# A change to a kernel

A Trainium2 kernel in raw Bass. Each change is traced through the code before it is run; then its result is given, and at the end why.

## The inputs

From the reference program:

~~~python
kernel_name = 'mk_lm_tower_d1_tok_ids512_r4_8582a1'
~~~

The reference program's inputs, by name, type and shape:

~~~text
x: int32 [8, 256]
L0_tok_weight: float32 [8000, 128]
L0_attn_Wx: float32 [512, 128]
L0_attn_bx: float32 [512]
L0_attn_Wfx: float32 [512, 128]
L0_attn_bfx: float32 [512]
L0_attn_Wslice: float32 [32, 64]
L0_attn_bslice: float32 [32]
L0_attn_Wq: float32 [64, 64]
L0_attn_Wk: float32 [64, 64]
L0_attn_Wv: float32 [64, 64]
L0_attn_Wout: float32 [128, 512]
L0_attn_bout: float32 [128]
L0_attn_temperature: float32 [1, 8, 1, 1]
L0_ffn_Wq: float32 [512, 128]
L0_ffn_bq: float32 [512]
L0_ffn_ln_g: float32 [64]
L0_ffn_ln_b: float32 [64]
L0_ffn_keys0: float32 [64, 32]
L0_ffn_keys1: float32 [64, 32]
L0_ffn_expert_down: float32 [4096, 128]
L0_ffn_expert_up: float32 [4096, 128]
~~~

## The kernel

This version passes the check below. Parts that the changes do not touch are left out, as marked.

~~~python
import concourse.bass as bass
import concourse.mybir as mybir
from contextlib import ExitStack
def tower_program(nc, ids, tok, wx, wfxT, wsT, bxT, bfx, bslice, attn_wq, attn_wk, attn_wv, woutT, bout,
                  temperature, ffn_wqT, bq, ln_g, ln_b, keys0, keys1, downT, up, out):
    F32, I32 = mybir.dt.float32, mybir.dt.int32
    ALU, ACT, AX = mybir.AluOpType, mybir.ActivationFunctionType, mybir.AxisListType.X
    ds = bass.ds
    P = 128
    TILES = ids.shape[1]
    D = tok.shape[1]
    TPB = 2
    BATCHES = TILES // TPB
    H = temperature.shape[1]
    DH = wsT.shape[0]
    M = wsT.shape[1]
    HM = H * M
    CH = HM // P
    HPC = H // CH
    INNER = H * DH
    PK = keys0.shape[0]
    HALF = keys0.shape[1]
    K = 16
    HS = 2 * H
    E = 2 * PK
    LO = 16
    HI = E // LO
    EPS = 1e-5
    IDX = 7
    UNIT = float(2 ** 23) * 1000 / 1024
    ONE = float(2 ** 23)
    TOP = 2 ** 31 - 2 ** 24
    LEAST = 2.0 ** -126
    RECTS = [(0, 1, 0, 16), (1, 16, 0, 1), (1, 2, 1, 8), (2, 8, 1, 2), (2, 5, 2, 5)]
    NC = sum((a1 - a0) * (b1 - b0) for a0, a1, b0, b1 in RECTS)
    GRP = 4
    NG = P // GRP // 4
    ctx = ExitStack()
    with ctx:
        def sb(name, shape, dt=F32):
            return ctx.enter_context(nc.sbuf_tensor(name, shape, dt))
        def ps(name, shape=(P, 512)):
            return ctx.enter_context(nc.psum_tensor(name, list(shape), F32))
        def sem(name):
            return ctx.enter_context(nc.semaphore(name))
        ident = sb("ident", [P, P])
        ones = sb("ones", [1, P])
        idx_iota = sb("idx_iota", [P, PK], I32)
        lo_iota = sb("lo_iota", [P, LO])
        hi_iota = sb("hi_iota", [P, HI])
        eps_c = sb("eps_c", [P, HS])
        mhalf_c = sb("mhalf_c", [P, HS])
        top_c = sb("top_c", [P, H], I32)
        one_bias = sb("one_bias", [P, 1])
        exp_bias = sb("exp_bias", [P, 1])
        spare = sb("spare", [P, 2])
        ids_sb = sb("ids_sb", [P, TILES], I32)
        wx_sb = sb("wx_sb", [DH, H, D])
        wfxT_sb = sb("wfxT_sb", [D, INNER])
        wsT_sb = sb("wsT_sb", [DH, M])
        bxT_sb = sb("bxT_sb", [DH, H])
        bfx_sb = sb("bfx_sb", [1, INNER])
        bsl_sb = sb("bsl_sb", [1, M])
        aq_sb = sb("aq_sb", [DH, DH])
        ak_sb = sb("ak_sb", [DH, DH])
        av_sb = sb("av_sb", [DH, DH])
        wout_sb = sb("wout_sb", [DH, H, D])
        bout_sb = sb("bout_sb", [1, D])
        temp_sb = sb("temp_sb", [P, H])
        rtemp = sb("rtemp", [P, H])
        lw = sb("lw", [D, HM])
        lb = sb("lb", [1, HM])
        mqk = sb("mqk", [DH, DH])
        vw = sb("vw", [DH, H, D])
        wqT_sb = sb("wqT_sb", [D, H, DH])
        bq_sb = sb("bq_sb", [1, H, DH])
        g_sb = sb("g_sb", [P, DH])
        b_sb = sb("b_sb", [P, DH])
        wmean = sb("wmean", [P, 2, H])
        wqc = sb("wqc", [D, H, DH])
        bqc = sb("bqc", [1, H, DH])
        wqg = sb("wqg", [D, H, DH])
        bqg = sb("bqg", [1, H, DH])
        k_raw = sb("k_raw", [PK, 2, HALF])
        k_sq = sb("k_sq", [PK, 2, HALF])
        k_ss = sb("k_ss", [PK, 2])
        k_rn = sb("k_rn", [PK, 2])
        k_unit = sb("k_unit", [PK, 2, 2, HALF])
        kb = sb("kb", [P, 4, PK])
        downT_sb = sb("downT_sb", [D, E])
        up_sb = sb("up_sb", [E, D])
        h_all = sb("h_all", [P, TILES, D])
        gate = sb("gate", [P, TILES, E])
        a_st = sb("a_st", [P, TPB, 6])
        a_mv = sb("a_mv", [P, TPB, 2])
        a_rs = sb("a_rs", [P, TPB])
        a_x = sb("a_x", [P, TPB, D + 1])
        a_xT = sb("a_xT", [P, TPB, P])
        a_mx = sb("a_mx", [P, TPB * H])
        a_e = sb("a_e", [P, TPB * H, M])
        a_sum = sb("a_sum", [P, TPB * H])
        a_rsum = sb("a_rsum", [P, TPB * H])
        a_sw = sb("a_sw", [P, TPB, HM])
        a_swT = sb("a_swT", [P, CH, TPB * P])
        a_den = sb("a_den", [P, CH])
        a_rden = sb("a_rden", [P, CH])
        a_sn = sb("a_sn", [P, CH, D + 1])
        a_snT = sb("a_snT", [P, HM])
        a_nnT = sb("a_nnT", [1, HM])
        a_stT = sb("a_stT", [DH, HM])
        a_uT = sb("a_uT", [DH, HM])
        a_sv = sb("a_sv", [P, CH, D])
        a_smx = sb("a_smx", [P, CH])
# ... lines 114 to 134 left out
        q_n = sb("q_n", [P, HS, HALF])
        q_nT = sb("q_nT", [P, 4, P])
        y = [sb(f"y{k}", [P, HS * PK], I32) for k in range(2)]
        key = sb("key", [P, HS, PK])
        keym = sb("keym", [P, HS, PK])
        best = [sb(f"best{k}", [P, HS, K]) for k in range(2)]
        base = [sb(f"base{k}", [P, HS], I32) for k in range(2)]
        based = sb("based", [P, H], I32)
        rel = sb("rel", [P, HS, K], I32)
        cand = sb("cand", [P, H, NC], I32)
        candc = sb("candc", [P, H, NC])
        candm = sb("candm", [P, H, NC])
        win = sb("win", [P, H, K])
        valb = sb("valb", [P, H * K], I32)
        hlb = sb("hlb", [P, 2, H * K], I32)
        wexp = [sb(f"wexp{k}", [P, H, K]) for k in range(2)]
        hl = [sb(f"hl{k}", [P, 2, H * K]) for k in range(2)]
# ... lines 152 to 164 left out
        pM = ps("pM")
        pQ = ps("pQ")
        pS = ps("pS", [P, 1024])
        pT = ps("pT")
        loaded = sem("loaded"); ids_in = sem("ids_in"); gathered0 = sem("gathered0"); gathered = sem("gathered")
        pc = sem("pc"); setup_v = sem("setup_v"); setup_p = sem("setup_p"); setup_t = sem("setup_t")
        setup_a = sem("setup_a")
        A = {n: sem("a_" + n + "_done") for n in (
            "st", "mv", "t", "rs", "x", "xTp", "xT", "lg", "mx", "sub", "exp", "sum", "rsum", "sw", "s", "swTp", "swT",
            "den", "rden", "sn", "snTp", "snT", "stp", "stT", "up", "uT", "scp", "smx", "ssub", "sexp", "ssum",
            "srs", "at", "atT", "pp", "p", "op", "h2")}
        F = {n: sem("f_" + n + "_done") for n in (
            "st", "mv", "t", "rs", "x2", "x2Tp", "x2T", "q", "inner", "sq", "gate", "ss", "t1", "t2", "rq", "qr", "q1",
            "sq2", "ss2", "t3", "rn", "qn", "qnTp", "qnT", "sc", "y")}
        S = {n: sem("s_" + n + "_done") for n in (
            "key", "first", "mask", "second", "base", "based", "rel", "cand", "clamp", "wfirst", "wmask", "wsecond",
            "dec", "wexp", "hl", "wsum", "wrec", "wn", "t3p", "t3", "ohl", "ohh", "ohw", "sctp", "sct",
            "act", "actTp", "actT", "mix", "res")}
        spilled = sem("spilled")
        wacc_in = [sem(f"wacc_in{k}") for k in range(2)]
        stored = [sem(f"stored{k}") for k in range(2)]
        LOADS = [(wx_sb[:, :, :], wx.rearrange("(h d) i -> d h i", d=DH)), (wsT_sb[:, :], wsT), (bxT_sb[:, :], bxT),
                 (bsl_sb[:, :], bslice), (temp_sb[:, :], temperature.partition_broadcast(P)),
                 (aq_sb[:, :], attn_wq), (ak_sb[:, :], attn_wk), (av_sb[:, :], attn_wv),
                 (wout_sb[:, :, :], woutT.rearrange("(h i) o -> i h o", i=DH)), (wfxT_sb[:, :], wfxT),
                 (bfx_sb[:, :], bfx), (bout_sb[:, :], bout),
                 (wqT_sb[:, :, :], ffn_wqT.rearrange("p (h d) -> p h d", d=DH)),
                 (bq_sb[:, :, :], bq.rearrange("p (h d) -> p h d", d=DH)),
                 (g_sb[:, :], ln_g.partition_broadcast(P)), (b_sb[:, :], ln_b.partition_broadcast(P)),
                 (k_raw[:, 0, :], keys0), (k_raw[:, 1, :], keys1), (downT_sb[:, :], downT), (up_sb[:, :], up[0:E, :])]
        ALL_LOADED = 16 * len(LOADS)
        FIRST, LAST = -1, BATCHES + 1
        LOOP0, LOOP1 = 3, BATCHES - 1
        def by_group(row):
            return row.rearrange("p (g n) -> p n g", g=GRP).unsqueeze(2).broadcast_to([P, P // GRP, HI, GRP])
        def stages(i, k):
            if i is None:
                return True, True, True, True, True, True
            t = [2 * i + k - n for n in range(5)]
            return (i + 1 < BATCHES, *[0 <= x < TILES for x in t])
        scratch = [nc.dram_tensor(f"scratch{k}", [P, E], F32, kind="Internal").ap() for k in range(2)]
        block = ctx.enter_context(nc.Block())
        @block.sync
        def _(sp):
            sp.dma_start(ids_sb[:, :], ids).then_inc(ids_in, 16)
            for dst, src in LOADS:
                sp.dma_start(dst, src).then_inc(loaded, 16)
            def slot(i, k, on):
                _, _, _, _, sc_on, mix_on = on
                t3_, t4 = 2 * i + k - 3, 2 * i + k - 4
                if mix_on:
                    sp.wait_ge(S["res"], t4 + 1)
                    sp.dma_start(out[ds(t4 * P, P), :], res[k][:, :]).then_inc(stored[k], 16)
                if sc_on:
                    kk = 1 - k
                    sp.wait_ge(S["sct"], t3_ + 1)
                    sp.wait_ge(S["act"], max(t3_ - 1, 0) if isinstance(t3_, int) else t3_ - 1)
                    for g in range(GRP):
                        sp.dma_start(
                            scratch[kk].rearrange("(g c j) (h l) -> g (j h) c l", g=GRP, c=NG, l=LO)[g],
                            sct[g:P:GRP, :, g * LO:(g + 1) * LO]).then_inc(spilled, 16)
                    sp.wait_ge(spilled, 16 * GRP * (t3_ + 1))
                    sp.dma_start(wacc[kk][:, :], scratch[kk]).then_inc(wacc_in[kk], 16)
            for i in range(FIRST, LOOP0):
                for k in range(2):
                    slot(i, k, stages(i, k))
            with sp.Fori(LOOP0, LOOP1) as i:
                for k in range(2):
                    slot(i, k, stages(None, k))
            for i in range(LOOP1, LAST + 1):
                for k in range(2):
                    slot(i, k, stages(i, k))
            for k in range(2):
                sp.wait_ge(stored[k], 16 * (TILES // 2))
        @block.gpsimd
        def _(gp):
            G = nc.gpsimd
# ... lines 242 to 246 left out
            for t in range(TILES):
                G.indirect_dma_start(h_all[:, t, :], None, tok[:, :],
                                     bass.IndirectOffsetOnAxis(ap=ids_sb[:, t:t + 1], axis=0)).then_inc(
                                         gathered0 if t < TPB else gathered, 16)
                if t == TPB - 1:
                    G.iota(idx_iota[:, :], [[1, PK]], 0, 0)
# ... lines 253 to 257 left out
                    gp.wait_ge(pc, 3)
                    gp.wait_ge(setup_v, 1)
                    G.tensor_tensor(k_rn[:, :], k_ss[:, :], mhalf_c[0:PK, 0:2], ALU.pow).then_inc(setup_p, 1)
            def slot(i, k, on):
                att, q_on, _, pair_on, sc_on, mix_on = on
                b = i + 1
                t0, t2, t3_, t4 = 2 * i + k, 2 * i + k - 2, 2 * i + k - 3, 2 * i + k - 4
                if mix_on:
                    gp.wait_ge(wacc_in[k], 16 * (i - 1))
                    gp.wait_ge(F["gate"], i - 1)
                    gp.wait_ge(S["actTp"], t4)
                    G.tensor_tensor(act[:, :], wacc[k][:, :], gate[:, ds(t4, 1), :], ALU.mult).then_inc(S["act"], 1)
                if q_on:
                    gp.wait_ge(F["mv"], t0 + 1)
# ... lines 272 to 279 left out
                if pair_on:
# ... lines 281 to 283 left out
                    gp.wait_ge(S["base"], t2 + 1)
                    G.tensor_tensor(based[:, :], bs[:, :, 1], top_c[:, :], ALU.subtract).then_inc(S["based"], 1)
                    G.tensor_tensor(rl[:, :, 0, :], bt[:, :, 0, :],
                                    bs[:, :, 0:1].broadcast_to([P, H, K]), ALU.subtract)
                    gp.wait_ge(S["based"], t2 + 1)
                    G.tensor_tensor(rl[:, :, 1, :], bt[:, :, 1, :],
                                    based[:, :].unsqueeze(2).broadcast_to([P, H, K]), ALU.subtract
                                    ).then_inc(S["rel"], 1)
                    gp.wait_ge(S["rel"], t2 + 1)
                    gp.wait_ge(S["clamp"], t2)
                    at = 0
                    for n, (a0, a1, b0, b1) in enumerate(RECTS):
                        na, nb = a1 - a0, b1 - b0
                        o = cand[:, :, at:at + na * nb].rearrange("p h (a b) -> p h a b", b=nb)
                        ins = G.tensor_tensor(
                            o, rl[:, :, 0, a0:a1].unsqueeze(3).broadcast_to([P, H, na, nb]),
                            rl[:, :, 1, b0:b1].unsqueeze(2).broadcast_to([P, H, na, nb]), ALU.add)
                        at += na * nb
                    ins.then_inc(S["cand"], 1)
                if sc_on:
# ... lines 304 to 307 left out
                    G.tensor_tensor(wn[:, :, :], wexp[kk][:, :, :],
                                    wrec[:, :].unsqueeze(2).broadcast_to([P, H, K]), ALU.mult).then_inc(S["wn"], 1)
                if q_on:
                    gp.wait_ge(pc, 3)
                    gp.wait_ge(F["ss"], t0 + 1)
                    G.tensor_scalar(q_t[:, :], q_ss[:, :], 1.0 / DH, EPS, ALU.mult, ALU.add).then_inc(F["t1"], 1)
                    gp.wait_ge(F["t1"], t0 + 1)
                    G.tensor_tensor(q_rs[:, :], q_t[:, :], mhalf_c[:, 0:H], ALU.pow).then_inc(F["rq"], 1)
                    gp.wait_ge(F["qr"], t0 + 1)
                    G.tensor_tensor(q_1[:, :, :], q_r[:, :, :], b_sb[:, :].unsqueeze(1).broadcast_to([P, H, DH]),
                                    ALU.add).then_inc(F["q1"], 1)
                if att and k == 0:
                    gp.wait_ge(A["rsum"], b + 1)
                    G.tensor_tensor(a_sw[:, :, :].rearrange("p t (h m) -> p (t h) m", m=M), a_e[:, :, :],
                                    a_rsum[:, :].unsqueeze(2).broadcast_to([P, TPB * H, M]),
                                    ALU.mult).then_inc(A["sw"], 1)
                if sc_on:
                    gp.wait_ge(S["ohh"], t3_ + 1)
                    gp.wait_ge(S["sctp"], t3_)
                    G.tensor_tensor(ohw[:, :, :, :], ohh[:, :, :, :], by_group(t3[:, 0, :]), ALU.mult).then_inc(S["ohw"], 1)
                if q_on:
                    gp.wait_ge(F["ss2"], t0 + 1)
                    G.tensor_tensor(q_rn[:, :], q_ss2[:, :], mhalf_c[:, :], ALU.pow).then_inc(F["rn"], 1)
                    gp.wait_ge(F["rn"], t0 + 1)
                    G.tensor_tensor(q_n[:, :, :], q_1[:, :, :].rearrange("p h (s d) -> p (h s) d", d=HALF),
                                    q_rn[:, :].unsqueeze(2).broadcast_to([P, HS, HALF]),
                                    ALU.mult).then_inc(F["qn"], 1)
            for i in range(FIRST, LOOP0):
                for k in range(2):
                    slot(i, k, stages(i, k))
            with gp.Fori(LOOP0, LOOP1) as i:
                for k in range(2):
                    slot(i, k, stages(None, k))
            for i in range(LOOP1, LAST + 1):
                for k in range(2):
                    slot(i, k, stages(i, k))
        @block.vector
        def _(dv):
            V = nc.vector
            V.memset(ones[:, :], 1.0)
            V.memset(one_bias[:, :], ONE)
            V.memset(exp_bias[:, :], -float(TOP >> IDX) / UNIT)
            V.memset(kb[:, :, :], 0.0)
            for k in range(TPB):
                V.memset(a_x[:, k, D:D + 1], 1.0)
            dv.wait_ge(loaded, ALL_LOADED)
            V.tensor_tensor(k_sq[:, :, :], k_raw[:, :, :], k_raw[:, :, :], ALU.mult).then_inc(setup_t, 1)
            dv.wait_ge(setup_t, 1)
            V.tensor_reduce(k_rn[:, :], k_sq[:, :, :], AX, ALU.add).then_inc(setup_t, 1)
            dv.wait_ge(setup_t, 2)
            V.tensor_scalar(k_ss[:, :], k_rn[:, :], 1e-24, None, ALU.max).then_inc(setup_v, 1)
            V.reciprocal(rtemp[:, :], temp_sb[:, :])
            V.tensor_reduce(wmean[:, 0, :], wqT_sb[:, :, :], AX, ALU.add)
            V.tensor_reduce(wmean[0:1, 1, :], bq_sb[:, :, :], AX, ALU.add).then_inc(setup_t, 1)
            dv.wait_ge(setup_t, 3)
            V.tensor_scalar(wmean[:, 0, :], wmean[:, 0, :], 1.0 / DH, None, ALU.mult)
            V.tensor_scalar(wmean[0:1, 1, :], wmean[0:1, 1, :], 1.0 / DH, None, ALU.mult).then_inc(setup_t, 1)
            dv.wait_ge(setup_t, 4)
            V.tensor_tensor(wqc[:, :, :], wqT_sb[:, :, :], wmean[:, 0, :].unsqueeze(2).broadcast_to([D, H, DH]),
                            ALU.subtract)
            V.tensor_tensor(bqc[:, :, :], bq_sb[:, :, :], wmean[0:1, 1, :].unsqueeze(2).broadcast_to([1, H, DH]),
                            ALU.subtract).then_inc(setup_t, 1)
            dv.wait_ge(setup_t, 5)
            V.tensor_tensor(wqg[:, :, :], wqc[:, :, :], g_sb[:, :].unsqueeze(1).broadcast_to([D, H, DH]), ALU.mult)
            V.tensor_tensor(bqg[:, :, :], bqc[:, :, :], g_sb[0:1, :].unsqueeze(1).broadcast_to([1, H, DH]),
                            ALU.mult)
            dv.wait_ge(setup_p, 1)
            for s in range(2):
                for r in range(2):
                    V.tensor_scalar(k_unit[:, r, s, :], k_raw[:, s, :], k_rn[:, s:s + 1], None,
                                    ALU.mult).then_inc(setup_v, 1)
            dv.wait_ge(setup_a, 1)
            V.tensor_tensor(lw[:, :].rearrange("p (h m) -> p h m", m=M),
                            pA[:, 0:HM].rearrange("p (h m) -> p h m", m=M),
                            rtemp[:, :].unsqueeze(2).broadcast_to([D, H, M]), ALU.mult)
            V.tensor_tensor(lb[:, :].rearrange("p (h m) -> p h m", m=M),
                            pB[0:1, 0:HM].rearrange("p (h m) -> p h m", m=M),
                            rtemp[0:1, :].unsqueeze(2).broadcast_to([1, H, M]), ALU.mult)
            V.tensor_copy(mqk[:, :], pC[0:DH, 0:DH])
            for n in range(2):
                V.tensor_copy(vw[:, 4 * n:4 * n + 4, :], pS[0:DH, 512 * n:512 * n + 512].rearrange(
                    "p (h o) -> p h o", o=D))
            for n in range(4):
                last = V.tensor_copy(kb[32 * n:32 * n + 32, n, :], pQ[32 * n:32 * n + 32, 0:PK])
            last.then_inc(setup_v, 1)
            def att_stats(b):
                dv.wait_ge(gathered0, 16 * TPB)
                if not isinstance(b, int) or b > 0:
                    dv.wait_ge(gathered, 16 * (TILES - TPB))
                for k in range(TPB):
                    last = V.bn_stats(a_st[:, k, :], h_all[:, ds(b * TPB + k, 1), :])
                last.then_inc(A["st"], 1)
                dv.wait_ge(A["st"], b + 1)
                V.memset(spare[:, 0:1], 0.0)
                for k in range(TPB):
                    last = V.bn_aggr(a_mv[:, k, :], a_st[:, k, :])
                last.then_inc(A["mv"], 1)
            def att_norm(b):
                dv.wait_ge(A["rs"], b + 1)
                for k in range(TPB):
                    last = V.tensor_scalar(a_x[:, k, 0:D], h_all[:, ds(b * TPB + k, 1), :].squeeze(1), a_mv[:, k, 0:1],
                                           a_rs[:, k:k + 1], ALU.subtract, ALU.mult)
                last.then_inc(A["x"], 1)
            lg = pB[:, :].rearrange("p (g m) -> p g m", m=M)
            def att_max(b):
                dv.wait_ge(A["lg"], b + 1)
                V.tensor_reduce(a_mx[:, :], lg, AX, ALU.max).then_inc(A["mx"], 1)
            def att_sub(b):
                dv.wait_ge(A["mx"], b + 1)
                V.tensor_tensor(a_e[:, :, :], lg, a_mx[:, :].unsqueeze(2).broadcast_to([P, TPB * H, M]),
                                ALU.subtract).then_inc(A["sub"], 1)
            def att_sum(b):
                dv.wait_ge(A["exp"], b + 1)
                V.tensor_reduce(a_sum[:, :], a_e[:, :, :], AX, ALU.add).then_inc(A["sum"], 1)
            def att_rsum(b):
                dv.wait_ge(A["sum"], b + 1)
                V.reciprocal(a_rsum[:, :], a_sum[:, :]).then_inc(A["rsum"], 1)
            sl = pC[:, 0:CH * (D + 1)].rearrange("p (c d) -> p c d", d=D + 1)
            def att_token(b):
                dv.wait_ge(A["s"], b + 1)
                V.tensor_scalar(a_den[:, :], sl[:, :, D], EPS, None, ALU.add).then_inc(A["den"], 1)
                dv.wait_ge(A["den"], b + 1)
                V.reciprocal(a_rden[:, :], a_den[:, :]).then_inc(A["rden"], 1)
                dv.wait_ge(A["rden"], b + 1)
                V.tensor_tensor(a_sn[:, :, :], sl, a_rden[:, :].unsqueeze(2).broadcast_to([P, CH, D + 1]),
                                ALU.mult).then_inc(A["sn"], 1)
            scp = pA[:, 256:256 + CH * M].rearrange("p (c m) -> p c m", m=M)
            def att_smax(b):
                dv.wait_ge(A["scp"], b + 1)
                V.tensor_reduce(a_smx[:, :], scp, AX, ALU.max).then_inc(A["smx"], 1)
                dv.wait_ge(A["smx"], b + 1)
                V.tensor_tensor(a_se[:, :, :], scp, a_smx[:, :].unsqueeze(2).broadcast_to([P, CH, M]),
                                ALU.subtract).then_inc(A["ssub"], 1)
            def att_ssum(b):
                dv.wait_ge(A["sexp"], b + 1)
                V.tensor_reduce(a_ssum[:, :], a_se[:, :, :], AX, ALU.add).then_inc(A["ssum"], 1)
                dv.wait_ge(A["ssum"], b + 1)
                V.reciprocal(a_srs[:, :], a_ssum[:, :]).then_inc(A["srs"], 1)
            def att_probs(b):
                dv.wait_ge(A["srs"], b + 1)
                V.tensor_tensor(a_at[:, :, :], a_se[:, :, :], a_srs[:, :].unsqueeze(2).broadcast_to([P, CH, M]),
                                ALU.mult).then_inc(A["at"], 1)
                dv.wait_ge(A["at"], b + 1)
                V.transpose(a_atT[:, :, :].rearrange("p c m -> p (c m)"),
                            a_at[:, :, :].rearrange("p c m -> p (c m)")).then_inc(A["atT"], 1)
            def att_residual(b):
                dv.wait_ge(A["op"], b + 1)
                hb = h_all[:, ds(b * TPB, TPB), :]
                V.tensor_tensor(hb, pB[:, 0:TPB * D].rearrange("p (t d) -> p t d", d=D), hb,
                                ALU.add).then_inc(A["h2"], 1)
            def slot(i, k, on):
# ... lines 459 to 480 left out
                if q_on:
                    dv.wait_ge(F["rs"], t0 + 1)
                    V.tensor_scalar(x2[k][:, :], h_all[:, ds(t0, 1), :].squeeze(1), l_mv[k][:, 0:1], l_rs[k][:, :],
                                    ALU.subtract, ALU.mult).then_inc(F["x2"], 1)
                if sc_on:
                    dv.wait_ge(S["wsum"], t3_ + 1)
# ... lines 487 to 489 left out
                if list_on:
                    dv.wait_ge(setup_v, 6)
                    dv.wait_ge(S["key"], t1 + 1)
                    for l in range(HS // 2):
# ... lines 494 to 510 left out
                if pair_on:
                    dv.wait_ge(S["cand"], t2 + 1)
                    V.tensor_scalar(candc[:, :, :], cand[:, :, :].bitcast(F32), LEAST, None,
                                    ALU.max).then_inc(S["clamp"], 1)
                    dv.wait_ge(setup_v, 6)
                    dv.wait_ge(S["clamp"], t2 + 1)
                    for h in range(H):
                        last = V.max(win[:, h, 0:8], candc[:, h, :])
                    last.then_inc(S["wfirst"], 1)
                if q_on:
                    dv.wait_ge(F["rq"], t0 + 1)
                    V.tensor_tensor(q_r[:, :, :], pS[:, 0:INNER].rearrange("p (h d) -> p h d", d=DH),
                                    q_rs[:, :].unsqueeze(2).broadcast_to([P, H, DH]), ALU.mult).then_inc(F["qr"], 1)
                if sc_on:
                    dv.wait_ge(S["t3"], t3_ + 1)
# ... lines 526 to 556 left out
                if pair_on:
                    dv.wait_ge(S["wfirst"], t2 + 1)
                    for h in range(H):
                        last = V.scalar_tensor_tensor(candm[:, h, :], candc[:, h, :], win[:, h, 7:8],
                                                      candc[:, h, :], ALU.is_lt, ALU.mult)
                        if h == 1 and q_on:
                            dv.wait_ge(F["t3"], t0 + 1)
# ... lines 564 to 568 left out
                if list_on:
                    dv.wait_ge(setup_v, 6)
                    dv.wait_ge(S["mask"], t1 + 1)
                    for l in range(HS):
                        last = V.max(best[kk][:, l, 8:16], keym[:, l, :])
                    last.then_inc(S["second"], 1)
                if pair_on:
                    dv.wait_ge(setup_v, 6)
                    dv.wait_ge(S["wmask"], t2 + 1)
                    for h in range(H):
# ... lines 579 to 582 left out
                if list_on:
                    dv.wait_ge(S["second"], t1 + 1)
                    V.tensor_scalar(
                        base[kk][:, :], best[kk][:, :, 0].bitcast(I32), -2 ** IDX, None,
                        ALU.bitwise_and).then_inc(S["base"], 1)
                if pair_on:
                    wi = win[:, :, :].bitcast(I32).rearrange("p h n -> p (h n)")
                    dv.wait_ge(S["wsecond"], t2 + 1)
                    V.tensor_scalar(valb[:, :], wi, IDX, None, ALU.logical_shift_right)
# ... lines 592 to 595 left out
            for i in range(FIRST, LOOP0):
                for k in range(2):
                    slot(i, k, stages(i, k))
            with dv.Fori(LOOP0, LOOP1) as i:
                for k in range(2):
                    slot(i, k, stages(None, k))
            for i in range(LOOP1, LAST + 1):
                for k in range(2):
                    slot(i, k, stages(i, k))
        @block.tensor
        def _(pe):
            T = nc.tensor
            def row_bias(o, row, n):
                return T.matmul(o, ones[0:1, 0:n], row, start=False, stop=True)
            pe.wait_ge(loaded, ALL_LOADED)
            pe.wait_ge(setup_v, 1)
            for h in range(H):
                T.matmul(pA[:, h * M:(h + 1) * M], wx_sb[:, h, :], wsT_sb[:, :], start=True, stop=True)
            for h in range(H):
                o = pB[0:1, h * M:(h + 1) * M]
                T.matmul(o, bxT_sb[:, h:h + 1], wsT_sb[:, :], start=True, stop=False)
                T.matmul(o, ones[0:1, 0:1], bsl_sb[:, :], start=False, stop=True)
            T.matmul(pC[0:DH, 0:DH], aq_sb[:, :], ak_sb[:, :], start=True, stop=True)
            for n in range(2):
                T.matmul(pS[0:DH, 512 * n:512 * n + 512], av_sb[:, :], wout_sb[:, 4 * n:4 * n + 4, :],
                         start=True, stop=True)
            pe.wait_ge(setup_v, 5)
            pe.wait_ge(pc, 2)
            T.transpose(pQ[:, 0:PK], k_unit[:, :, :, :].rearrange("p r s d -> p (r s d)"),
                        ident[0:PK, 0:PK]).then_inc(setup_a, 1)
            pe.wait_ge(setup_v, 6)
            def att_xT(b):
                pe.wait_ge(A["x"], b + 1)
                for k in range(TPB):
                    last = T.transpose(pA[:, k * P:(k + 1) * P], a_x[:, k, 0:D], ident[:, :])
                last.then_inc(A["xTp"], 1)
            def att_logits(b):
                pe.wait_ge(A["xT"], b + 1)
                for k in range(TPB):
                    o = pB[:, k * HM:(k + 1) * HM]
                    T.matmul(o, a_xT[:, k, :], lw[:, :], start=True, stop=False)
                    last = row_bias(o, lb[:, :], P)
                last.then_inc(A["lg"], 1)
            def att_slice(b):
                pe.wait_ge(A["sw"], b + 1)
                for c in range(CH):
                    for k in range(TPB):
                        last = T.matmul(pC[:, c * (D + 1):(c + 1) * (D + 1)], a_sw[:, k, c * P:(c + 1) * P],
                                        a_x[:, k, :], start=(k == 0), stop=(k == TPB - 1))
                last.then_inc(A["s"], 1)
                for c in range(CH):
                    for k in range(TPB):
                        last = T.transpose(pB[:, (c * TPB + k) * P:(c * TPB + k + 1) * P],
                                           a_sw[:, k, c * P:(c + 1) * P], ident[:, :])
                last.then_inc(A["swTp"], 1)
            def att_snT(b):
                pe.wait_ge(A["sn"], b + 1)
                for c in range(CH):
                    T.transpose(pA[:, c * P:(c + 1) * P], a_sn[:, c, 0:D], ident[:, :])
                    last = T.matmul(pA[0:1, 256 + c * P:256 + (c + 1) * P], a_sn[:, c, D:D + 1], ident[:, :],
                                    start=True, stop=True)
                last.then_inc(A["snTp"], 1)
            def att_st(b):
                pe.wait_ge(setup_v, 6)
                pe.wait_ge(A["snT"], b + 1)
                for h in range(H):
                    o = pC[0:DH, h * M:(h + 1) * M]
                    T.matmul(o, wfxT_sb[:, h * DH:(h + 1) * DH], a_snT[:, h * M:(h + 1) * M], start=True, stop=False)
                    last = T.matmul(o, bfx_sb[0:1, h * DH:(h + 1) * DH], a_nnT[0:1, h * M:(h + 1) * M],
                                    start=False, stop=True)
                last.then_inc(A["stp"], 1)
            def att_uv(b):
                pe.wait_ge(setup_v, 6)
                pe.wait_ge(A["stT"], b + 1)
                T.matmul(pC[0:DH, 256:512], mqk[:, :], a_stT[:, :], start=True, stop=True)
                for h in range(H):
                    c, j = divmod(h, HPC)
                    last = T.matmul(pA[32 * j:32 * j + 32, c * D:(c + 1) * D], a_stT[:, h * M:(h + 1) * M],
                                    vw[:, h, :], start=True, stop=True)
                last.then_inc(A["up"], 1)
            def att_scores(b):
                pe.wait_ge(setup_v, 6)
                pe.wait_ge(A["uT"], b + 1)
                for h in range(H):
                    c, j = divmod(h, HPC)
                    last = T.matmul(pA[32 * j:32 * j + 32, 256 + c * M:256 + (c + 1) * M],
                                    a_uT[:, h * M:(h + 1) * M], a_stT[:, h * M:(h + 1) * M], start=True, stop=True)
                last.then_inc(A["scp"], 1)
            def att_mix(b):
                pe.wait_ge(setup_v, 6)
                pe.wait_ge(A["atT"], b + 1)
                for h in range(H):
                    c, j = divmod(h, HPC)
                    last = T.matmul(pC[32 * j:32 * j + 32, c * D:(c + 1) * D], a_atT[32 * j:32 * j + 32, c, :],
                                    a_sv[32 * j:32 * j + 32, c, :], start=True, stop=True)
                last.then_inc(A["pp"], 1)
            def att_out(b):
                pe.wait_ge(A["p"], b + 1)
                for k in range(TPB):
                    o = pB[:, k * D:(k + 1) * D]
                    for c in range(CH):
                        T.matmul(o, a_swT[:, c, k * P:(k + 1) * P], a_p[:, c, :], start=(c == 0), stop=False)
                    last = row_bias(o, bout_sb[:, :], P)
                last.then_inc(A["op"], 1)
            def slot(i, k, on):
                att, q_on, _, _, sc_on, mix_on = on
                b = i + 1
                t0, t3_, t4 = 2 * i + k, 2 * i + k - 3, 2 * i + k - 4
                if mix_on:
                    pe.wait_ge(S["act"], t4 + 1)
                    T.transpose(pT[:, 384:512], act[:, :], ident[:, :]).then_inc(S["actTp"], 1)
                if q_on:
                    if k == 0:
                        pe.wait_ge(F["gate"], i)
                    pe.wait_ge(F["x2"], t0 + 1)
                    T.transpose(pM[:, 0:P], x2[k][:, :], ident[:, :]).then_inc(F["x2Tp"], 1)
                if att and k == 0:
                    att_xT(b)
                if mix_on:
                    pe.wait_ge(S["actT"], t4 + 1)
                    T.matmul(pT[:, 384:512], actT[:, :], up_sb[:, :], start=True, stop=True).then_inc(S["mix"], 1)
                if q_on:
                    pe.wait_ge(F["x2T"], t0 + 1)
                    T.matmul(pQ[:, :], x2T[k][:, :], wqc[:, :, :], start=True, stop=False)
                    row_bias(pQ[:, :], bqc[:, :, :], P)
                    pe.wait_ge(F["y"], t0)
                    T.matmul(pS[:, 0:INNER], x2T[k][:, :], wqg[:, :, :], start=True, stop=False)
                    row_bias(pS[:, 0:INNER], bqg[:, :, :], P).then_inc(F["q"], 1)
                    T.matmul(pM[:, P + k * P:2 * P + k * P], x2T[k][:, :], downT_sb[:, :],
                             start=True, stop=True).then_inc(F["inner"], 1)
                if att and k == 0:
                    att_logits(b)
                if sc_on:
                    pe.wait_ge(S["wn"], t3_ + 1)
                    pe.wait_ge(S["hl"], t3_ + 1)
                    pe.wait_ge(S["sct"], t3_)
                    pe.wait_ge(S["res"], t4 + 1 if mix_on else 0)
                    T.transpose(pT[:, 0:P], wn[:, :, :].rearrange("p h n -> p (h n)"), ident[:, :])
                    for n in range(2):
                        last = T.transpose(pT[:, (n + 1) * P:(n + 2) * P], hl[1 - k][:, n, :], ident[:, :])
                    last.then_inc(S["t3p"], 1)
                if att and k == 0:
                    att_slice(b)
                    att_snT(b) if not (q_on or sc_on) else None
                if att and k == 1:
                    att_st(b)
                    att_uv(b)
                    att_scores(b)
                if q_on:
                    pe.wait_ge(F["qn"], t0 + 1)
                    for c in range(4):
                        last = T.transpose(pQ[:, c * P:(c + 1) * P],
                                           q_n[:, 4 * c:4 * c + 4, :].rearrange("p l d -> p (l d)"), ident[:, :])
                    last.then_inc(F["qnTp"], 1)
                if sc_on:
                    pe.wait_ge(S["ohw"], t3_ + 1)
                    pe.wait_ge(S["ohl"], t3_ + 1)
                    for c in range(NG):
                        for j in range(4):
                            first = c * 4 + j
                            last = T.matmul(pT[32 * j:32 * j + 32, c * GRP * LO:(c + 1) * GRP * LO],
                                            ohw[:, first, :, :].rearrange("p h g -> p (h g)"),
                                            ohl[:, first:P:P // GRP, :], start=True, stop=True)
                    last.then_inc(S["sctp"], 1)
                if q_on:
                    pe.wait_ge(F["qnT"], t0 + 1)
                    for c in range(4):
                        last = T.matmul(pS[:, c * 256:(c + 1) * 256], q_nT[:, c, :], kb[:, :, :],
                                        start=True, stop=True)
                    last.then_inc(F["sc"], 1)
                if att and k == 0 and (q_on or sc_on):
                    att_snT(b)
                if att and k == 1:
                    att_mix(b)
                    att_out(b)
            for i in range(FIRST, LOOP0):
                for k in range(2):
                    slot(i, k, stages(i, k))
            with pe.Fori(LOOP0, LOOP1) as i:
                for k in range(2):
                    slot(i, k, stages(None, k))
# ... lines 777 to 780 left out
        def _(ac):
            C = nc.scalar
            def copy(o, i_):
                return C.activation(o, i_, ACT.Copy)
            def att_xT(b):
                ac.wait_ge(A["xTp"], b + 1)
                copy(a_xT[:, :, :].rearrange("p t n -> p (t n)"), pA[:, 0:TPB * P]).then_inc(A["xT"], 1)
            def att_exp(b):
                ac.wait_ge(A["sub"], b + 1)
                C.activation(a_e[:, :, :], a_e[:, :, :], ACT.Exp).then_inc(A["exp"], 1)
            def att_swT(b):
                ac.wait_ge(A["swTp"], b + 1)
                copy(a_swT[:, :, :].rearrange("p c n -> p (c n)"), pB[:, :]).then_inc(A["swT"], 1)
            def att_snT(b):
                ac.wait_ge(A["snTp"], b + 1)
                copy(a_snT[:, :], pA[:, 0:HM])
                copy(a_nnT[:, :], pA[0:1, 256:256 + HM]).then_inc(A["snT"], 1)
            def att_stT(b):
                ac.wait_ge(A["stp"], b + 1)
                copy(a_stT[:, :], pC[0:DH, 0:HM]).then_inc(A["stT"], 1)
            def att_uT(b):
                ac.wait_ge(A["up"], b + 1)
                copy(a_uT[:, :], pC[0:DH, 256:512])
                copy(a_sv[:, :, :].rearrange("p c d -> p (c d)"), pA[:, 0:CH * D]).then_inc(A["uT"], 1)
            def att_sexp(b):
                ac.wait_ge(A["ssub"], b + 1)
                C.activation(a_se[:, :, :], a_se[:, :, :], ACT.Exp, scale=DH ** -0.5).then_inc(A["sexp"], 1)
            def att_p(b):
                ac.wait_ge(A["pp"], b + 1)
                copy(a_p[:, :, :].rearrange("p c d -> p (c d)"), pC[:, 0:CH * D]).then_inc(A["p"], 1)
            def slot(i, k, on):
# ... lines 812 to 848 left out
                if q_on:
                    ac.wait_ge(F["qnTp"], t0 + 1)
                    copy(q_nT[:, :, :].rearrange("p c t -> p (c t)"), pQ[:, :]).then_inc(F["qnT"], 1)
                if sc_on:
                    ac.wait_ge(S["sctp"], t3_ + 1)
# ... lines 854 to 880 left out
def kernel(**inputs):
# ... lines 882 to 887 left out
    B, N = x.shape
    D = a["L0_tok_weight"].shape[1]
    P, DH, PK = 128, a["L0_attn_Wslice"].shape[1], a["L0_ffn_keys0"].shape[0]
# ... lines 891 to 902 left out
    for name, v in arrays:
        v = np.ascontiguousarray(v)
        feed[name + "_dram"] = v
        args.append(nc.dram_tensor(name + "_dram", v.shape, mb.dt.from_np(v.dtype), kind="ExternalInput").ap())
    args.append(nc.dram_tensor("out_dram", (B * N, D), mb.dt.float32, kind="ExternalOutput").ap())
# ... lines 908 to 911 left out
~~~

## The check

Each version is built for the chip and then run in the instruction-level simulator with its race detector on. The run must end, and the outputs must be finite and agree with the reference within bounds. A version can fail by a data race, a semaphore race, a deadlock, NaN or inf, wrong values, a read of memory that it has not written, or a refusal by the build. The simulator fills memory that was never written with NaN and refuses most reads of bytes that still belong to an earlier tile.

## Change 1, to the kernel above

~~~diff
--- before.py
+++ after.py
@@ -3,7 +3,7 @@
 from contextlib import ExitStack
 def tower_program(nc, ids, tok, wx, wfxT, wsT, bxT, bfx, bslice, attn_wq, attn_wk, attn_wv, woutT, bout,
                   temperature, ffn_wqT, bq, ln_g, ln_b, keys0, keys1, downT, up, out):
-    F32, I32 = mybir.dt.float32, mybir.dt.int32
+    F32, I32, BF16 = mybir.dt.float32, mybir.dt.int32, mybir.dt.bfloat16
     ALU, ACT, AX = mybir.AluOpType, mybir.ActivationFunctionType, mybir.AxisListType.X
     ds = bass.ds
     P = 128
@@ -35,6 +35,8 @@
     NC = sum((a1 - a0) * (b1 - b0) for a0, a1, b0, b1 in RECTS)
     GRP = 4
     NG = P // GRP // 4
+    BQC, BQG, BLG, BOUT = 0, INNER, 2 * INNER, 2 * INNER + HM
+    ROWS = BOUT + D
     ctx = ExitStack()
     with ctx:
         def sb(name, shape, dt=F32):
@@ -44,7 +46,11 @@
         def sem(name):
             return ctx.enter_context(nc.semaphore(name))
         ident = sb("ident", [P, P])
-        ones = sb("ones", [1, P])
+        ones = sb("ones", [1, 1])
+        pick = sb("pick", [96, P], BF16)
+        rows = sb("rows", [1, ROWS])
+        rest = sb("rest", [1, 2, ROWS])
+        parts = sb("parts", [96, ROWS], BF16)
         idx_iota = sb("idx_iota", [P, PK], I32)
         lo_iota = sb("lo_iota", [P, LO])
         hi_iota = sb("hi_iota", [P, HI])
@@ -65,11 +71,9 @@
         ak_sb = sb("ak_sb", [DH, DH])
         av_sb = sb("av_sb", [DH, DH])
         wout_sb = sb("wout_sb", [DH, H, D])
-        bout_sb = sb("bout_sb", [1, D])
         temp_sb = sb("temp_sb", [P, H])
         rtemp = sb("rtemp", [P, H])
         lw = sb("lw", [D, HM])
-        lb = sb("lb", [1, HM])
         mqk = sb("mqk", [DH, DH])
         vw = sb("vw", [DH, H, D])
         wqT_sb = sb("wqT_sb", [D, H, DH])
@@ -78,15 +82,13 @@
         b_sb = sb("b_sb", [P, DH])
         wmean = sb("wmean", [P, 2, H])
         wqc = sb("wqc", [D, H, DH])
-        bqc = sb("bqc", [1, H, DH])
         wqg = sb("wqg", [D, H, DH])
-        bqg = sb("bqg", [1, H, DH])
         k_raw = sb("k_raw", [PK, 2, HALF])
         k_sq = sb("k_sq", [PK, 2, HALF])
         k_ss = sb("k_ss", [PK, 2])
         k_rn = sb("k_rn", [PK, 2])
         k_unit = sb("k_unit", [PK, 2, 2, HALF])
-        kb = sb("kb", [P, 4, PK])
+        kb = sb("kb", [P, PK])
         downT_sb = sb("downT_sb", [D, E])
         up_sb = sb("up_sb", [E, D])
         h_all = sb("h_all", [P, TILES, D])
@@ -187,7 +189,7 @@
                  (bsl_sb[:, :], bslice), (temp_sb[:, :], temperature.partition_broadcast(P)),
                  (aq_sb[:, :], attn_wq), (ak_sb[:, :], attn_wk), (av_sb[:, :], attn_wv),
                  (wout_sb[:, :, :], woutT.rearrange("(h i) o -> i h o", i=DH)), (wfxT_sb[:, :], wfxT),
-                 (bfx_sb[:, :], bfx), (bout_sb[:, :], bout),
+                 (bfx_sb[:, :], bfx), (rows[:, BOUT:ROWS], bout),
                  (wqT_sb[:, :, :], ffn_wqT.rearrange("p (h d) -> p h d", d=DH)),
                  (bq_sb[:, :, :], bq.rearrange("p (h d) -> p h d", d=DH)),
                  (g_sb[:, :], ln_g.partition_broadcast(P)), (b_sb[:, :], ln_b.partition_broadcast(P)),
@@ -344,10 +346,14 @@
         @block.vector
         def _(dv):
             V = nc.vector
+            bqc = rows[:, BQC:BQC + INNER].rearrange("p (h d) -> p h d", d=DH)
+            bqg = rows[:, BQG:BQG + INNER].rearrange("p (h d) -> p h d", d=DH)
+            brow = rows[:, BLG:BLG + HM].rearrange("p (h m) -> p h m", m=M)
             V.memset(ones[:, :], 1.0)
+            V.memset(pick[:, :], 0.0)
+            V.memset(parts[:, :], 0.0)
             V.memset(one_bias[:, :], ONE)
             V.memset(exp_bias[:, :], -float(TOP >> IDX) / UNIT)
-            V.memset(kb[:, :, :], 0.0)
             for k in range(TPB):
                 V.memset(a_x[:, k, D:D + 1], 1.0)
             dv.wait_ge(loaded, ALL_LOADED)
@@ -365,11 +371,11 @@
             dv.wait_ge(setup_t, 4)
             V.tensor_tensor(wqc[:, :, :], wqT_sb[:, :, :], wmean[:, 0, :].unsqueeze(2).broadcast_to([D, H, DH]),
                             ALU.subtract)
-            V.tensor_tensor(bqc[:, :, :], bq_sb[:, :, :], wmean[0:1, 1, :].unsqueeze(2).broadcast_to([1, H, DH]),
+            V.tensor_tensor(bqc, bq_sb[:, :, :], wmean[0:1, 1, :].unsqueeze(2).broadcast_to([1, H, DH]),
                             ALU.subtract).then_inc(setup_t, 1)
             dv.wait_ge(setup_t, 5)
             V.tensor_tensor(wqg[:, :, :], wqc[:, :, :], g_sb[:, :].unsqueeze(1).broadcast_to([D, H, DH]), ALU.mult)
-            V.tensor_tensor(bqg[:, :, :], bqc[:, :, :], g_sb[0:1, :].unsqueeze(1).broadcast_to([1, H, DH]),
+            V.tensor_tensor(bqg, bqc, g_sb[0:1, :].unsqueeze(1).broadcast_to([1, H, DH]),
                             ALU.mult)
             dv.wait_ge(setup_p, 1)
             for s in range(2):
@@ -380,16 +386,24 @@
             V.tensor_tensor(lw[:, :].rearrange("p (h m) -> p h m", m=M),
                             pA[:, 0:HM].rearrange("p (h m) -> p h m", m=M),
                             rtemp[:, :].unsqueeze(2).broadcast_to([D, H, M]), ALU.mult)
-            V.tensor_tensor(lb[:, :].rearrange("p (h m) -> p h m", m=M),
+            V.tensor_tensor(brow,
                             pB[0:1, 0:HM].rearrange("p (h m) -> p h m", m=M),
-                            rtemp[0:1, :].unsqueeze(2).broadcast_to([1, H, M]), ALU.mult)
+                            rtemp[0:1, :].unsqueeze(2).broadcast_to([1, H, M]), ALU.mult).then_inc(setup_t, 1)
+            dv.wait_ge(setup_t, 6)
+            for n in range(3):
+                V.memset(pick[32 * n:32 * n + 1, :], 1.0)
+                left = rows[:, :] if n == 0 else rest[:, n - 1, :]
+                V.tensor_copy(parts[32 * n:32 * n + 1, :], left).then_inc(setup_t, 1)
+                if n < 2:
+                    dv.wait_ge(setup_t, 7 + 2 * n)
+                    V.tensor_tensor(rest[:, n, :], left, parts[32 * n:32 * n + 1, :],
+                                    ALU.subtract).then_inc(setup_t, 1)
+                    dv.wait_ge(setup_t, 8 + 2 * n)
             V.tensor_copy(mqk[:, :], pC[0:DH, 0:DH])
             for n in range(2):
                 V.tensor_copy(vw[:, 4 * n:4 * n + 4, :], pS[0:DH, 512 * n:512 * n + 512].rearrange(
                     "p (h o) -> p h o", o=D))
-            for n in range(4):
-                last = V.tensor_copy(kb[32 * n:32 * n + 32, n, :], pQ[32 * n:32 * n + 32, 0:PK])
-            last.then_inc(setup_v, 1)
+            V.tensor_copy(kb[:, :], pQ[:, 0:PK]).then_inc(setup_v, 1)
             def att_stats(b):
                 dv.wait_ge(gathered0, 16 * TPB)
                 if not isinstance(b, int) or b > 0:
@@ -605,8 +619,8 @@
         @block.tensor
         def _(pe):
             T = nc.tensor
-            def row_bias(o, row, n):
-                return T.matmul(o, ones[0:1, 0:n], row, start=False, stop=True)
+            def row_bias(o, at, n):
+                return T.matmul(o, pick[:, :], parts[:, at:at + n], start=False, stop=True)
             pe.wait_ge(loaded, ALL_LOADED)
             pe.wait_ge(setup_v, 1)
             for h in range(H):
@@ -634,7 +648,7 @@
                 for k in range(TPB):
                     o = pB[:, k * HM:(k + 1) * HM]
                     T.matmul(o, a_xT[:, k, :], lw[:, :], start=True, stop=False)
-                    last = row_bias(o, lb[:, :], P)
+                    last = row_bias(o, BLG, HM)
                 last.then_inc(A["lg"], 1)
             def att_slice(b):
                 pe.wait_ge(A["sw"], b + 1)
@@ -695,7 +709,7 @@
                     o = pB[:, k * D:(k + 1) * D]
                     for c in range(CH):
                         T.matmul(o, a_swT[:, c, k * P:(k + 1) * P], a_p[:, c, :], start=(c == 0), stop=False)
-                    last = row_bias(o, bout_sb[:, :], P)
+                    last = row_bias(o, BOUT, D)
                 last.then_inc(A["op"], 1)
             def slot(i, k, on):
                 att, q_on, _, _, sc_on, mix_on = on
@@ -717,10 +731,10 @@
                 if q_on:
                     pe.wait_ge(F["x2T"], t0 + 1)
                     T.matmul(pQ[:, :], x2T[k][:, :], wqc[:, :, :], start=True, stop=False)
-                    row_bias(pQ[:, :], bqc[:, :, :], P)
+                    row_bias(pQ[:, :], BQC, INNER)
                     pe.wait_ge(F["y"], t0)
                     T.matmul(pS[:, 0:INNER], x2T[k][:, :], wqg[:, :, :], start=True, stop=False)
-                    row_bias(pS[:, 0:INNER], bqg[:, :, :], P).then_inc(F["q"], 1)
+                    row_bias(pS[:, 0:INNER], BQG, INNER).then_inc(F["q"], 1)
                     T.matmul(pM[:, P + k * P:2 * P + k * P], x2T[k][:, :], downT_sb[:, :],
                              start=True, stop=True).then_inc(F["inner"], 1)
                 if att and k == 0:
@@ -759,9 +773,11 @@
                     last.then_inc(S["sctp"], 1)
                 if q_on:
                     pe.wait_ge(F["qnT"], t0 + 1)
-                    for c in range(4):
-                        last = T.matmul(pS[:, c * 256:(c + 1) * 256], q_nT[:, c, :], kb[:, :, :],
-                                        start=True, stop=True)
+                    for c in (0, 2, 1, 3):
+                        for n in range(4):
+                            l = 4 * c + n
+                            last = T.matmul(pS[:, l * PK:(l + 1) * PK], q_nT[32 * n:32 * n + 32, c, :],
+                                            kb[32 * n:32 * n + 32, :], start=True, stop=True)
                     last.then_inc(F["sc"], 1)
                 if att and k == 0 and (q_on or sc_on):
                     att_snT(b)
~~~

### Trace

1. Hunks in order.
 - `BF16` and the offsets `BQC, BQG, BLG, BOUT`, `ROWS` are added.
 - `ones` shrinks to [1,1]. New SBUF tensors are `pick` [96,P] bf16, `rows` [1,ROWS], `rest` [1,2,ROWS] and `parts` [96,ROWS] bf16.
 - `bout_sb`, `lb`, `bqc` and `bqg` leave SBUF, and `kb` becomes [P,PK].
 - The `bout` load lands in `rows[:, BOUT:ROWS]`.
 - Vector setup gets memsets of `pick` and `parts`, views into `rows`, a three-step split with `setup_t` counts 6 to 11, and one `kb` copy.
 - `row_bias` becomes a bf16 matmul over 96 partitions, with four call sites changed (banks of pB, pQ, pS).
 - The score matmuls go from 4 with K=128 to 16 with K=32, into `pS`.

2. Sizes. H is 8, from `vw` written as 4 heads twice. HM is 256, since `a_uT` sits at `pC[0:DH, 256:512]` and two HM groups fill pB; so M = 32. The old score matmul wrote 256 columns from `kb[:, :, :]`, so PK = 64. Four lists times HALF fill 128 partitions, so HALF = 32, DH = 64 and INNER = 512. D is 128, so ROWS = 1024 + 256 + 128 = 1408. The SBUF total cannot be formed, because some allocations are left out. Growth is about 13 KiB per partition.

3. Does every part of `rows` have a writer before the split? BOUT..ROWS comes by DMA, covered by `dv.wait_ge(loaded, ALL_LOADED)`; the LOADS count is unchanged. `bqc` fills 0..511 and increments `setup_t` to 5. `bqg` fills 512..1023 behind `dv.wait_ge(setup_t, 5)`. `brow` fills 1024..1279 and increments to 6. Vector is a strict FIFO, and `dv.wait_ge(setup_t, 6)` follows the last of these writers. Nothing in `rows` is unwritten.

4. The split counts. n=0: the copy to `parts[0:1]` raises `setup_t` to 7, wait 7, the subtract into `rest[:, 0, :]` raises it to 8, wait 8. n=1: copy 9, wait 9 (7+2), subtract 10, wait 10. n=2: copy 11, no wait. All increments come from Vector, each wait equals the running total, so no wait can be met by a different increment. The earlier zero memsets of `pick` and `parts` are separated from the later row writes by these waits.

5. Is the subtract at n=1 legal? Its inputs are `left = rest[:, 0, :]` at partition 0 and `parts[32:33, :]` at partition 32, both in SBUF. The Trainium skill's VectorE page says the compiler back end refuses a `tensor_tensor` whose SBUF inputs start on different partitions (NCC_IBIR297), and that on the chip such an instruction can hang with a later one unless there is a wait on it. The hang half closes with `dv.wait_ge(setup_t, 8 + 2 * n)`, value 10, immediately after it. The refusal half stays possible: it depends on whether the build applies that back-end check, which the printed code does not show.

6. Are the bias operands written before PE reads them? The last `parts` copy precedes `V.tensor_copy(kb[:, :], pQ[:, 0:PK]).then_inc(setup_v, 1)` on Vector. `setup_v` is 1 after `k_ss`, 5 after four `k_unit` writes, 6 after `kb`. PE has `pe.wait_ge(setup_v, 6)` before its slots. Rows 1..31, 33..63 and 65..95 of both operands are zero from the memsets. Closed.

7. Are the biases accurate? Three bf16 terms of 8 significant bits each recover close to the full fp32 row. `pick` has ones at partitions 0, 32 and 64, so each output row gets the sum of the three terms, accumulated in fp32 PSUM with `start=False` after a matmul that set the same columns. Both operands are bf16. The widths 512, 256 and 128 fit one bank. No wrong value here.

8. Is `ones` at [1,1] still enough? The printed remaining use is `ones[0:1, 0:1]` in the setup of pB. It is.

9. Does the score layout survive? `pQ` holds the transpose of `p (r s d)`, so partitions 32n..32n+31 carry group n = 2r + s. The old code placed group n in column block n of a block-diagonal `kb`; the new `kb[32 * n:32 * n + 32, :]` is the same block. Column start `l*PK` with l = 4c+n equals c*256 + n*64, as before. The values agree.

10. PSUM use of the 16 score matmuls. `pS` is 1024 fp32 wide: columns 0..511 in one bank, 512..1023 in the next. c=0 writes columns 0, 64, 128 and 192 of the first bank. Then c=2 writes 512..767 of the second bank, c=1 writes 256..511 of the first, c=3 writes 768..1023 of the second. The c order alternates banks only after every four matmuls.

11. Inside one c, the four matmuls take operands at partitions 0, 32, 64 and 96, with K=32. The tile rows are therefore 0, 32, 64 and 96: four different row tiles. Each writes all 128 partitions of the same bank. Does anything keep them apart? There is no wait or semaphore between them; only `last.then_inc(F["sc"], 1)` follows the sixteenth.

12. Does PE issue order suffice? The skill's TensorE page says matmuls in distinct row groups run concurrently, starting about 4 ns apart, though they start and end in order. Its PSUM page says different row tiles cannot access one PSUM bank at the same time, that software must synchronise them, and that such writes to one bank and quadrant raise a collision at four or more fp32 columns. Here each writes 64 columns. For c=0, n=0 against n=1, the quadrants are all four and the bank is the same, so the rule is broken. Disjoint columns 0..63 and 64..127 do not help, because the rule goes by bank and quadrant.

13. Does the older `att_mix` share this pattern? It uses row tile j but writes `pC[32 * j:32 * j + 32, ...]`, so different row tiles go to different quadrants. Its case is different and closes. The old score matmul had K=128, a single row tile, so this conflict is new with the change.

14. Other ordering on `pS` and `pQ`. The scores follow `pe.wait_ge(F["qnT"], t0 + 1)`, and `qn` depends, through `q_1`, on the Vector read of the earlier `pS` contents (`F["qr"]`). The single `F["sc"]` increment still occurs once per slot, so the counts are unchanged. Readers of the scores lie in left-out lines of `slot`.

15. Weighing. Counts, values and first writers close. Two faults remain. The n=1 subtract with inputs on partitions 0 and 32 could be refused at build, if the back-end check is applied. The unsynchronised row tiles writing one bank of `pS` occur in every q slot, on every schedule. The second is the firmer fault, since nothing in the code orders those writes beyond issue order. The forecast is a PSUM bank conflict among the score matmuls. A build refusal is the next possibility, and a pass is possible if the check does not model row-tile concurrency.

Verdict before the run: it fails with a data race (chance of passing: 36 in 100).

### Result

The version failed with a data race.

~~~text
PsumBankConflict: PSUM bank conflict (core 0): PE WRITE(pS) and the earlier PE WRITE(pS) both use PSUM bank 5, partitions 0-31, and nothing orders them: the earlier instruction is PE instruction #118 and engine PE is only synchronized with PE instructions through #117. PSUM collision: two Tensor Engine matmuls from different row tiles (stationary operands at SBUF partitions 0 and 32, tiling mode 32x128) write the same PSUM bank quadrant (partitions 0-127 and 0-127) without ordering. The PE array runs different row tiles of one tiling mode concurrently; on trn2 this is NRT error 1004 (PSUM_COLLISION) at 4 or more fp32 columns per matmul and silently wrong sums at 1-2 columns.
Prior Instruction I-2373 :  PE Matmult wait:S[f_qnT_done]>=1 out=[dt.float32@pS_set:[[1024, 128], [1, 64]]] in=[dt.float32@kb_set:[[64, 32], [1, 64]], dt.float32@q_nT_set:[[512, 32], [1, 128]]] start_tensor_calc=True stop_tensor_calc=True tile_size=(32, 128) tile_position=(0, 0) 
Current Instruction I-2374 :  PE Matmult out=[dt.float32@pS_set+64:[[1024, 128], [1, 64]]] in=[dt.float32@kb_set+2048:[[64, 32], [1, 64]], dt.float32@q_nT_set+16384:[[512, 32], [1, 128]]] start_tensor_calc=True stop_tensor_calc=True tile_size=(32, 128) tile_position=(32, 0) 
~~~

## Trying a fix

Steps 11 and 12 of the trace found this fault. I-2373 and I-2374 are the c=0 score matmuls of n=0 and n=1: tile positions (0, 0) and (32, 0), `pS` and `pS+64`, both in bank 5. One repair is a completion wait between row tiles.

~~~diff
--- before.py
+++ after.py
@@ -178,5 +178,5 @@
         F = {n: sem("f_" + n + "_done") for n in (
             "st", "mv", "t", "rs", "x2", "x2Tp", "x2T", "q", "inner", "sq", "gate", "ss", "t1", "t2", "rq", "qr", "q1",
-            "sq2", "ss2", "t3", "rn", "qn", "qnTp", "qnT", "sc", "y")}
+            "sq2", "ss2", "t3", "rn", "qn", "qnTp", "qnT", "row", "sc", "y")}
         S = {n: sem("s_" + n + "_done") for n in (
             "key", "first", "mask", "second", "base", "based", "rel", "cand", "clamp", "wfirst", "wmask", "wsecond",
@@ -774,6 +774,9 @@
                 if q_on:
                     pe.wait_ge(F["qnT"], t0 + 1)
-                    for c in (0, 2, 1, 3):
-                        for n in range(4):
+                    for n in range(4):
+                        if n > 0:
+                            last.then_inc(F["row"], 1)
+                            pe.wait_ge(F["row"], 3 * t0 + n)
+                        for c in range(4):
                             l = 4 * c + n
                             last = T.matmul(pS[:, l * PK:(l + 1) * PK], q_nT[32 * n:32 * n + 32, c, :],
~~~

All four matmuls of one row tile now issue together, and the next tile waits until the last of them has completed. Each slot adds three increments, so `3 * t0 + n` equals the running total, in the loop as well. Columns, operands and the single `F["sc"]` increment stay. The new risks are one more semaphore and the count expression, both small. A second fault could still sit in later slots or in the `BOUT` bias, which the first failure may have hidden. Chance of passing: 87 in 100.

The patched version passed the check.

The run confirms that a completion wait between row tiles removes the conflict under the check; the patched version was not run on a chip. It cures the fault and keeps K=32, the small `kb` and the bf16 biases, but gives up all overlap between row tiles. "A repair needs a completion wait" holds, with a wait or an explicit drain, for four row tiles sharing the two banks of `pS`; row tiles kept in separate banks would need none. No second fault showed.

## Why change 1 failed

The deciding rule is in the Trainium skill's PSUM page and in the message: different row tiles of one tiling mode must not write one bank and quadrant unordered; disjoint columns do not help. Before the change each score matmul had K=128, so a single row tile wrote `pS` and issue order was enough.

The fault is real on the chip: the skill measured error 1004 at four or more fp32 columns, and each matmul here writes 64.

The trace in hindsight. Steps 10 to 12 decided it, and they hold. Recounted: PK 64, ROWS 1408, `setup_t` ending at 11, and the columns of steps 9 and 10. Step 5's doubt is settled for this check only: the patched version keeps the subtract with inputs at partitions 0 and 32, and the check's build accepted it. The page that step 5 cites still says that the compiler back end refuses such inputs with NCC_IBIR297. The last step's doubt whether row-tile concurrency is modelled is settled by the message. The patched version keeps the column of every score, so the left-out readers of step 14 see the same layout.

To carry over. When a matmul is split along K into row tiles, list bank and quadrant of each output: different row tiles of one tiling mode must not write the same pair with only issue order between them, even at disjoint columns.
